# A change to a kernel

A Trainium2 kernel in raw Bass. Each change is traced through the code before it is run; then its result is given, and at the end why.

## The inputs

The reference program's inputs, by name, type and shape:

~~~text
x: float32 [4, 512, 256]
ctx_1024: float32 [4, 512, 256]
L0_xattn_wq: float32 [256, 256]
L0_xattn_bq: float32 [256]
L0_xattn_wk: float32 [256, 256]
L0_xattn_bk: float32 [256]
L0_xattn_wv: float32 [256, 256]
L0_xattn_bv: float32 [256]
L0_xattn_wo: float32 [256, 256]
L0_xattn_bo: float32 [256]
L0_ffn_routing_token: float32 [256]
L0_ffn_light_gamma: float32 [256]
L0_ffn_light_w1: float32 [256, 128]
L0_ffn_light_b1: float32 [128]
L0_ffn_light_w2: float32 [128, 256]
L0_ffn_light_b2: float32 [256]
L0_ffn_heavy_gamma: float32 [256]
L0_ffn_heavy_w1: float32 [256, 1024]
L0_ffn_heavy_b1: float32 [1024]
L0_ffn_heavy_w2: float32 [1024, 256]
L0_ffn_heavy_b2: float32 [256]
L1_xattn_W_reduce: float32 [256, 256]
L1_xattn_b_reduce: float32 [256]
L1_ffn_Wr: float32 [256, 8]
L1_ffn_router_bias: float32 [8]
L1_ffn_Wg: float32 [4, 256, 128]
L1_ffn_Wu: float32 [4, 256, 128]
L1_ffn_Wd: float32 [4, 128, 256]
L1_ffn_conv_w: float32 [4, 1, 256]
L1_ffn_conv_b: float32 [256]
L2_xattn_Wq: float32 [256, 256]
L2_xattn_Wk: float32 [256, 256]
L2_xattn_Wv: float32 [256, 256]
L2_xattn_Wp: float32 [256, 256]
L2_xattn_focusing_factor: float32 []
L2_ffn_router_w: float32 [256, 8]
L2_ffn_gate_w: float32 [8, 256, 256]
L2_ffn_up_w: float32 [8, 256, 256]
L2_ffn_down_w: float32 [8, 256, 256]
L2_ffn_shared_gate_w: float32 [256, 512]
L2_ffn_shared_up_w: float32 [256, 512]
L2_ffn_shared_down_w: float32 [512, 256]
L3_xattn_Wk1: float32 [256, 256]
L3_xattn_Wq1: float32 [256, 256]
L3_xattn_Wv1: float32 [256, 256]
L3_xattn_Wk2: float32 [256, 256]
L3_xattn_Wq2: float32 [256, 256]
L3_xattn_Wv2: float32 [256, 256]
L3_xattn_W1: float32 [256, 256]
L3_xattn_b1: float32 [256]
L3_xattn_W2: float32 [256, 256]
L3_xattn_b2: float32 [256]
L3_xattn_gamma: float32 [256]
L3_xattn_beta: float32 [256]
L3_ffn_w_gate: int32 [768, 256]
L3_ffn_w_up: int32 [768, 256]
L3_ffn_w_down: int32 [256, 768]
~~~

## The kernel

This version passes the check below. Parts that the changes do not touch are left out, as marked.

~~~python
from contextlib import ExitStack
import concourse.bass as bass
from concourse import mybir
F32 = mybir.dt.float32
BF16 = mybir.dt.bfloat16
I32 = mybir.dt.int32
ALU = mybir.AluOpType
ACT = mybir.ActivationFunctionType
AX_X = mybir.AxisListType.X
P = 128
NB, S, D = 4, 512, 256
NT = S // P
NH, DK = 16, 16
HG = 4
NG = NH // HG
BIG = 3.0e38
K_EFF = 256 * 9.0 / 8.0
TOP_HEAVY = 256
ROUNDS, ITERS = 4, 12
KEYW = 192
KEYPAD = 640
WIN = (512, 256, 288, 288)
WOFF = (0, 512, 768, 1056)
NSLOT = 2
CHUNK = 2048
WEIGHTS = [("wq", 1024), ("wk", 1024), ("wv", 512), ("wo", 512),
# ... lines 27 to 31 left out
WGROUPS = [("wq", "wo"), ("lw1", "lw2"), ("wred", "l1d"), ("w2q", "l2r"), ("k1", "f2")]
COLS = [("bq", 4), ("bk", 4), ("lgam", 2), ("hgam", 2), ("lb1", 1), ("hb1", 8), ("bred", 2),
        ("convw", 8), ("b1", 2), ("focus", 1)]
ROWS = [("bv", 256), ("bo", 256), ("lb2", 256), ("hb2", 256), ("convb", 256), ("b2", 256),
        ("gamma", 256), ("beta", 256), ("rt", 256), ("rbias", 8)]
CONST = [("rope", 512), ("fold", 128), ("ident", 128), ("gmask", 256), ("bmask", 136)]
CONSTB = [("identb", 128), ("mask0", 1344), ("band", 4 * KEYW), ("causal", 128), ("lt", 896), ("ge", 896)]
def offsets(table):
    at, out = 0, {}
    for name, n in table:
        out[name] = (at, n)
        at += n
    return out, at
def tiles_of_unit(u):
    qt = u // NG
    if qt == 0:
        return [(j,) for j in range(HG)]
    return ([None] if qt >= 2 else []) + [(0, 1), (2, 3)]
PT_TILES = [(u, heads) for u in range(NT * NG) for heads in tiles_of_unit(u)]
def psum_plan():
    out = []
    def use(key, bank):
        out.append((key, bank))
    def pair(name, banks):
        for i, bank in enumerate(banks):
            use((name, i), bank)
    for g in range(NG):
        use(("K", g), 2 + g % 2)
        use(("F", g), 4 + g % 2)
    pair("V", (6, 7))
    use("Vg", 2)
    pair("xT0", (0, 1))
    for g in range(NG):
        use(("Q", g), 3 + g % 3)
    for j in range(HG):
        use(("S", 0, j), j)
    for n, (u, heads) in enumerate(PT_TILES):
        if (n == 0 or PT_TILES[n - 1][0] != u) and u + 1 < NT * NG:
            for j in range(HG):
                use(("S", u + 1, j), j)
        use(("PT", n), 4 + n % 3)
        if n >= 2:
            plan_o(use, n - 2)
    plan_o(use, len(PT_TILES) - 2)
    plan_o(use, len(PT_TILES) - 1)
    pair("OT", (4, 5))
    pair("Y0", (0, 1))
    use("R", 2)
# ... lines 80 to 157 left out
    for key, bank in out:
        assert key not in where, key
        where[key] = (bank, count[bank])
        count[bank] += 1
    return where
def plan_o(use, n):
    u = PT_TILES[n][0]
    if u % NG == 0 and (n == 0 or PT_TILES[n - 1][0] != u):
        use(("O", u // NG), 7)
PLAN = psum_plan()
LN_INDEX = {0: 0, 1: 1, 2: 2, 3: 3, 4: 4, 5: 5, 6: 6, "6a": 7, "6b": 8, "6c": 9, 7: 10}
def network(nc, x_in, ctxT_in, ctxs_in, ctx0_in, w_in, stream_in, wint_in, cols_in, rows_in, const_in, constb_in, out):
    stack = ExitStack()
    with stack:
        def sb(name, shape, dt=F32):
            return stack.enter_context(nc.sbuf_tensor(name, shape, dt))
        def sem(name):
            return stack.enter_context(nc.semaphore(name))
# ... lines 176 to 188 left out
        def W(name, k=2):
            at, n = woff[name]
            return weights[:, at:at + n].rearrange("p (k n) -> p k n", k=k)
        def col(name, i=0):
            return cols[:, coff[name][0] + i:coff[name][0] + i + 1]
        def row(name, n=1):
            at, w = roff[name]
            r = rows[:, at:at + w]
            return r if n == 1 else r.unsqueeze(1).broadcast_to([P, n, w])
        def K(name):
            at, n = koff[name]
            return const[:, at:at + n]
        def KB(name):
            at, n = boff[name]
            return constb[:, at:at + n]
# ... lines 204 to 210 left out
        EVEN, ODD = 12288, 7168
# ... lines 212 to 214 left out
        def sm(n, shape=None):
            a = small[:, at_small[0]:at_small[0] + n]
            at_small[0] += n
            assert at_small[0] <= 512
            return a if shape is None else a.rearrange("p (a b) -> p a b", a=shape)
        class Area:
            def __init__(self, t, size):
                self.t, self.size, self.at = t, size, 0
            def take(self, n):
                a = self.t[:, self.at:self.at + n]
                self.at += n
                assert self.at <= self.size, self.at
                return a
        def v3(ap, a):
            return ap.rearrange("p (a b) -> p a b", a=a)
# ... lines 230 to 232 left out
        mv = sm(NT * 2, NT)
        var = sm(NT)
        rstd = sm(NT)
        nm = sm(8, 2)
        den = sm(NT * NH, NT)
        rden = sm(NH)
        rden4 = sm(NT)
# ... lines 240 to 268 left out
        ar = Area(even, EVEN)
        Kf = v3(ar.take(NG * S), NG)
        Qr = v3(ar.take(NG * S), NG)
        V0 = v3(ar.take(NT * D), NT)
        Vg = ar.take(D)
        probs = ar.take(2 * HG * S).rearrange("p (a b c) -> p a b c", a=2, b=HG)
        Kr = probs[:, 0]
        PTs = v3(ar.take(3 * S), 3)
        Ot = v3(ar.take(NT * D), NT)
        OT = probs[:, 0, 0:2]
        ctx0 = Ot[:, 0:2, 0:P]
        ar = Area(even, EVEN)
        kr1 = v3(ar.take(2 * KEYPAD), 2)
        P1 = v3(ar.take(NT * KEYW), NT)
        PT1 = v3(ar.take(NT * 256), NT)
        ar = Area(even, EVEN)
# ... lines 285 to 296 left out
        ar = Area(even, EVEN)
# ... lines 298 to 307 left out
        ar = Area(odd, ODD)
# ... lines 309 to 316 left out
        ar = Area(odd, ODD)
# ... lines 318 to 323 left out
        ar = Area(odd, ODD)
        sg5 = v3(ar.take(2 * S), 2)
        hid5 = ar.take(4 * S).rearrange("p (e f n) -> p e f n", e=2, f=2)
        ar = Area(odd, ODD)
# ... lines 328 to 330 left out
        ps = stack.enter_context(nc.psum_tensor("ps", [P, 8, 512], F32))
# ... lines 332 to 343 left out
        ctx_loaded = sem("ctx_loaded")
# ... lines 345 to 348 left out
        xn_ready = sem("xn_ready")
        x_biased = sem("x_biased")
        max_ready = sem("max_ready")
        global_ready = sem("global_ready")
        scol_ready = sem("scol_ready")
        rms_sum = sem("rms_sum")
        rms_ready = sem("rms_ready")
# ... lines 356 to 384 left out
        def bank(key):
            return PLAN[key][0]
        def psb(key):
            return ps[:, PLAN[key][0], :]
        def got(eng, key):
            eng.wait_ge(psum_filled[PLAN[key][0]], PLAN[key][1] + 1)
            return psb(key)
        def in_sbuf(eng, key):
            eng.wait_ge(psum_taken[PLAN[key][0]], PLAN[key][1] + 1)
        def meet(eng, b):
            eng.drain().then_inc(batch_done, 1)
            eng.wait_ge(go, b + 1)
            eng.sem_inc(passed, 1)
        block = stack.enter_context(nc.Block())
        @block.sync
        def _(sp):
            sp.dma_start(cols[:, :], cols_in).then_inc(const_loaded, 16)
            sp.dma_start(rows[:, :], rows_in).then_inc(const_loaded, 16)
            sp.dma_start(const[:, :], const_in).then_inc(const_loaded, 16)
            sp.dma_start(even[:, 0:bn], constb_in).then_inc(const_loaded, 16)
            for i, (a, z) in enumerate(WGROUPS):
                lo, hi = woff[a][0], woff[z][0] + woff[z][1]
                sp.dma_start(weights[:, lo:hi], w_in[:, lo:hi]).then_inc(w_loaded[i], 16)
            sp.dma_start(wint[:, :], wint_in).then_inc(wint_loaded, 16)
            with sp.Fori(0, NB) as b:
                sp.dma_start(x[:, :, :].rearrange("p t d -> p (t d)"),
                             x_in[bass.ds(b * P, P), :]).then_inc(x_loaded, 16)
                sp.dma_start(ctxT[:, :, :].rearrange("p t d -> p (t d)"),
                             ctxT_in[bass.ds(b * P, P), :]).then_inc(ctx_loaded, 16)
                sp.dma_start(ctxs[:, :, :].rearrange("p t d -> p (t d)"),
                             ctxs_in[bass.ds(b * P, P), :]).then_inc(ctx_loaded, 16)
                for k in range(2):
                    sp.dma_start(ctx0[:, k, :], ctx0_in[bass.ds(b * P, P), k * P:(k + 1) * P]).then_inc(ctx_loaded, 16)
                for c in range(12):
                    if c >= NSLOT:
                        got(sp, ("yh", 1) if c < 4 else ("Y5", c - 4, 1))
                    n = CHUNK if c < 2 else 1536
                    sp.dma_start(stream[:, c % NSLOT, 0:n],
                                 stream_in[c * P:(c + 1) * P, 0:n]).then_inc(chunk_loaded[c % NSLOT], 16)
                for i in range(2):
                    in_sbuf(sp, ("Y7", i))
                    sp.dma_start(out[bass.ds(b * P, P), i * 512:(i + 1) * 512],
                                 x[:, 2 * i:2 * i + 2, :].rearrange("p t d -> p (t d)")).then_inc(out_stored, 16)
                sp.wait_ge(out_stored, 32)
                sp.wait_ge(batch_done, 4)
                sp.sem_clear(range(first.num, last.num + 1))
                sp.drain().then_inc(go, 1)
        @block.gpsimd
        def _(pool):
# ... lines 434 to 438 left out
            g.memset(tb.rearrange("p t e -> p (t e)"), BIG).then_inc(setup_step, 1)
            pool.wait_ge(setup_step, 5)
            pool.wait_ge(const_loaded, 64)
            g.tensor_copy(constb[:, :], even[:, 0:bn]).then_inc(setup_done, 1)
            pool.wait_ge(wint_loaded, 16)
            g.tensor_scalar(wl3, wint[:, :], 1.0 / 127.0, None, ALU.mult).then_inc(setup_done, 1)
            pool.wait_ge(setup_done, 2)
            with pool.Fori(0, NB) as b:
                n = [0]
                def link(ins):
                    n[0] += 1
                    ins.then_inc(pool_step, 1)
                    pool.wait_ge(pool_step, n[0])
                def rstd_of(idx, eps):
                    pool.wait_ge(ln_stats, idx + 1)
                    link(g.tensor_scalar(var, mv[:, :, 1], eps, None, ALU.add))
                    g.tensor_tensor(rstd, var, mhalf, ALU.pow).then_inc(ln_rstd, 1)
                def add_row(idx, name):
                    pool.wait_ge(xn_ready, NT * (idx + 1))
                    g.tensor_tensor(x[:, :, :], x[:, :, :], row(name, NT), ALU.add).then_inc(x_biased, 1)
                rstd_of(0, 1e-5)
                add_row(0, "bo")
                for u in range(2 * NG, NT * NG):
                    for j in range(HG):
                        in_sbuf(pool, ("S", u, j))
                    g.tensor_copy(probs[:, u % 2, 0, 384:512].rearrange("p (j k) -> p j k", j=HG),
                                  probs[:, u % 2, :, 256:288]).then_inc(global_ready, 1)
                rstd_of(1, 1e-5)
                add_row(1, "lb2")
                pool.wait_ge(rms_sum, 1)
                link(g.tensor_scalar(ss, ss, 1e-24, None, ALU.max))
                link(g.tensor_tensor(rmsr, ss, mhalf, ALU.pow))
# ... lines 471 to 475 left out
                add_row(3, "convb")
                pool.wait_ge(x_biased, 3)
                pool.wait_ge(cw_ready, 1)
                link(g.tensor_tensor(c46, cw[:, :, 4], cw[:, :, 6], ALU.add))
                for t in range(NT):
# ... lines 481 to 483 left out
                    g.tensor_tensor(extra[:, t, :], pa3, x[:, t, :], ALU.add).then_inc(extra_ready, 1)
                    pool.wait_ge(extra_ready, t + 1)
                g.memset(V2[:, :, :, 128:129], 1.0).then_inc(ones_ready, 1)
                g.memset(yin[:, :, :, 16:19], 1.0).then_inc(ones_ready, 1)
# ... lines 488 to 508 left out
        def _(pe):
            T = nc.tensor
# ... lines 511 to 514 left out
            def room(key):
                if PLAN[key][1]:
                    pe.wait_ge(psum_taken[PLAN[key][0]], PLAN[key][1])
                return psb(key)
            def full(ins, key):
                ins.then_inc(psum_filled[bank(key)], 1)
            def mm(out_, lhs, rhs, ks, start=True, stop=True):
                ks = list(ks)
                for k in ks:
                    ins = T.matmul(out_, lhs(k), rhs(k), start=start and k == ks[0], stop=stop and k == ks[-1])
                return ins
            def tok(t):
                return slice(t * P, (t + 1) * P)
            def xT(s):
                a, c = room((f"xT{s}", 0)), room((f"xT{s}", 1))
                for t in range(NT):
                    pe.wait_ge(xn_ready, NT * LN_INDEX[s] + t + 1)
                    for h, o in enumerate((a, c)):
                        ins = T.transpose(o[:, tok(t)], xn[:, t, h * P:(h + 1) * P], ident)
                        if t == NT - 1:
                            full(ins, (f"xT{s}", h))
            def transposed(name, src):
                for h in range(2):
                    o = room((name, h))
                    for t in range(NT):
                        ins = T.transpose(o[:, tok(t)], src(t, h), ident)
                    full(ins, (name, h))
            def token_major(key_of, act_T, w, n=D):
                for i in range(2):
                    o = room(key_of(i))
                    for t in (2 * i, 2 * i + 1):
                        ins = mm(o[:, (t % 2) * D:(t % 2) * D + n], lambda k: act_T[:, k, tok(t)],
                                 lambda k: w[:, k, 0:n], range(2))
                    full(ins, key_of(i))
            def chan_major(key, w, c, act_T):
                full(mm(room(key), lambda k: w[:, k, c:c + P], lambda k: act_T[:, k, :], range(2)), key)
            with pe.Fori(0, NB) as b:
                pe.wait_ge(w_loaded[0], 16)
                pe.wait_ge(ctx_loaded, 64)
                for g in range(NG):
                    chan_major(("K", g), W("wk"), g * P, ctxT)
                    in_sbuf(pe, ("K", g))
                    full(T.matmul(room(("F", g)), K("fold"), Kr[:, g, :], start=True, stop=True), ("F", g))
                token_major(lambda i: ("V", i), ctxT, W("wv"))
                full(mm(room("Vg")[:, 0:D],
                        lambda k: ctx0[:, k, :],
                        lambda k: W("wv")[:, k, :], range(2)), "Vg")
                xT(0)
                in_sbuf(pe, ("xT0", 0))
                in_sbuf(pe, ("xT0", 1))
                for g in range(NG):
                    chan_major(("Q", g), W("wq"), g * P, xnT)
                for key in [("F", g) for g in range(NG)] + [("Q", g) for g in range(NG)] + [("V", 0), ("V", 1), "Vg"]:
                    in_sbuf(pe, key)
                def scores(u):
                    qt, g = divmod(u, NG)
                    outs = [room(("S", u, j)) for j in range(HG)]
                    for j, o in enumerate(outs):
                        r = slice(32 * j, 32 * j + 32)
                        q = Qr[r, g, tok(qt)]
                        k0 = max(0, qt - 1) * P
                        w = min(WIN[qt], 256) if qt else S
                        ins = T.matmul(o[:, 0:w], q, Kf[r, g, k0:k0 + w], start=True, stop=False)
                        if qt >= 2:
                            T.matmul(o[:, 256:288], q, Kf[r, g, 0:32], start=False, stop=False)
                    for j, o in enumerate(outs):
                        full(T.matmul(o[:, 0:WIN[qt]], identb, KB("mask0")[:, WOFF[qt]:WOFF[qt] + WIN[qt]],
                                      start=False, stop=True), ("S", u, j))
                def prob_T(n):
                    u, heads = PT_TILES[n]
                    qt = u // NG
                    o = room(("PT", n))
                    if heads is None:
                        pe.wait_ge(global_ready, u - 2 * NG + 1)
                        ins = T.transpose(o[:, 0:P], probs[:, u % 2, 0, 384:512], ident)
                    else:
                        blocks = NT if qt == 0 else 2
                        for i, j in enumerate(heads):
                            for c in range(blocks):
                                ins = T.transpose(o[:, (i * blocks + c) * P:(i * blocks + c + 1) * P],
                                                  probs[:, u % 2, j, tok(c)], ident)
                    full(ins, ("PT", n))
                def prob_V(n):
                    u, heads = PT_TILES[n]
                    qt, g = divmod(u, NG)
                    if ("O", qt) in PLAN and g == 0 and (n == 0 or PT_TILES[n - 1][0] != u):
                        room(("O", qt))
                    o = psb(("O", qt))
                    in_sbuf(pe, ("PT", n))
                    pt = PTs[:, n % 3, :]
                    if heads is None:
                        T.matmul(o[:, g * 64:(g + 1) * 64], pt[:, 0:P], Vg[:, g * 64:(g + 1) * 64],
                                 start=True, stop=False)
                        return
                    blocks = NT if qt == 0 else 2
                    for i, j in enumerate(heads):
                        h = g * HG + j
                        for c in range(blocks):
                            ins = T.matmul(o[:, h * DK:(h + 1) * DK],
                                           pt[:, (i * blocks + c) * P:(i * blocks + c + 1) * P],
                                           V0[:, (max(0, qt - 1) if qt else 0) + c, h * DK:(h + 1) * DK],
                                           start=(qt < 2 and c == 0),
                                           stop=(c == blocks - 1 and (qt < 2 or j == HG - 1)))
                    if g == NG - 1 and heads[-1] == HG - 1:
                        full(ins, ("O", qt))
                scores(0)
                for n, (u, heads) in enumerate(PT_TILES):
                    if n == 0 or PT_TILES[n - 1][0] != u:
                        if u + 1 < NT * NG:
                            scores(u + 1)
                        for j in range(HG):
                            in_sbuf(pe, ("S", u, j))
                    prob_T(n)
                    if n >= 2:
                        prob_V(n - 2)
                prob_V(len(PT_TILES) - 2)
                prob_V(len(PT_TILES) - 1)
                in_sbuf(pe, ("O", NT - 1))
                transposed("OT", lambda t, h: Ot[:, t, h * P:(h + 1) * P])
                in_sbuf(pe, ("OT", 0))
# ... lines 635 to 647 left out
                def heavy_w(m):
                    c = stream[:, m // 4, :]
                    return c[:, 0:1024].rearrange("p (k n) -> p k n", k=2), c[:, 1024:2048].rearrange("p (m n) -> p m n", m=4)
# ... lines 651 to 723 left out
                def router(s, w):
                    key = f"RT{s}"
                    o = room(key)
                    for t in range(NT):
                        ins = mm(o[:, t * 8:t * 8 + 8], lambda k: xnT[:, k, tok(t)], lambda k: w[:, k, :], range(2))
                    full(ins, key)
# ... lines 730 to 733 left out
                def down3(e):
                    in_sbuf(pe, ("U3", e))
                    for i in range(2):
                        o = room(("Y3", e, i))
                        for t in (2 * i, 2 * i + 1):
                            ins = T.matmul(o[:, (t % 2) * D:(t % 2 + 1) * D], hid3[:, e % 2, tok(t)],
                                           W("l1d", 4)[:, e, :], start=True, stop=True)
                        full(ins, ("Y3", e, i))
# ... lines 742 to 792 left out
                def expert_w(e, part):
                    return stream[:, e % 2, part * 512:(part + 1) * 512].rearrange("p (k n) -> p k n", k=2)
                def down5(e):
                    for f in range(2):
                        in_sbuf(pe, ("U5", e, f))
                    for i in range(2):
                        o = room(("Y5", e, i))
                        for t in (2 * i, 2 * i + 1):
                            ins = mm(o[:, (t % 2) * D:(t % 2 + 1) * D], lambda f: hid5[:, e % 2, f, tok(t)],
                                     lambda f: expert_w(e, 2)[:, f, :], range(2))
                            if t == NT - 1:
                                full(ins, ("Y5", e, i))
                        if i == 0:
                            full(ins, ("Y5", e, i))
# ... lines 807 to 885 left out
        def _(act):
            A = nc.scalar.activation
            act.wait_ge(setup_done, 1)
            act.wait_ge(const_loaded, 64)
            def taken(ins, key):
                ins.then_inc(psum_taken[bank(key)], 1)
            def copy(key, dst, src=None):
                o = got(act, key)
                taken(A(dst, o if src is None else src(o), ACT.Copy), key)
            with act.Fori(0, NB) as b:
                n_step = [0]
                def link(ins):
                    n_step[0] += 1
                    ins.then_inc(act_step, 1)
                    act.wait_ge(act_step, n_step[0])
                for g in range(NG):
                    copy(("F", g), Kf[:, g, :])
                copy(("xT0", 0), xnT[:, 0, :])
                for u in range(NT * NG):
                    qt, g = divmod(u, NG)
                    act.wait_ge(max_ready, u + 1)
                    for j in range(HG):
                        h = g * HG + j
                        taken(A(probs[:, u % 2, j, 0:WIN[qt]], psb(("S", u, j))[:, 0:WIN[qt]], ACT.Exp,
                                bias=nm[:, u % 2, j:j + 1], accum_out=den[:, qt, h:h + 1]), ("S", u, j))
                copy(("OT", 0), OT[:, 0, :])
                for t in range(NT):
                    act.wait_ge(xn_ready, NT + t + 1)
                    ins = A(hL[:, 0:D], xn[:, t, :], ACT.Square, accum_out=ss[:, t:t + 1])
# ... lines 915 to 921 left out
                def gelu(key, dst, bias):
                    o = got(act, key)
                    taken(A(dst, o, ACT.Gelu, bias=bias), key)
# ... lines 925 to 959 left out
                def focus_abs(w):
                    for i in range(2):
                        o = got(act, (w, i))
                        A(fa[:, 2 * i:2 * i + 2, :].rearrange("p t d -> p (t d)"), o, ACT.Abs, scale=0.01).then_inc(abs_ready, 1)
                def focus_rest(w, i):
                    in_sbuf(act, (w, 0))
                    in_sbuf(act, (w, 1))
                    A(fa, fb, ACT.Ln, bias=eps6).then_inc(log_ready, 1)
                    act.wait_ge(focus_in, i + 1)
                    for t in range(NT):
                        A(fb[:, t, :], fa[:, t, :], ACT.Exp, bias=fmax[:, t:t + 1],
                          accum_out=psumm[:, t:t + 1]).then_inc(focus_exp, 1)
# ... lines 972 to 999 left out
                def q_scaled(a, h):
                    o = got(act, ("Q6", a, h))
                    taken(A(Q6[:, h, :], o, ACT.Copy, scale=scale), ("Q6", a, h))
# ... lines 1003 to 1031 left out
        def _(dve):
            V = nc.vector
            dve.wait_ge(setup_done, 1)
            dve.wait_ge(const_loaded, 64)
            def taken(ins, key):
                ins.then_inc(psum_taken[bank(key)], 1)
            with dve.Fori(0, NB) as b:
                n_step = [0]
                def link(ins):
                    n_step[0] += 1
                    ins.then_inc(dve_step, 1)
                    dve.wait_ge(dve_step, n_step[0])
                def flat(ap):
                    return ap.rearrange("p t d -> p (t d)")
                def two(o):
                    return o.rearrange("p (t d) -> p t d", t=2)
                def copy(key, dst):
                    taken(V.tensor_copy(dst, got(dve, key)), key)
                def norm(s, src, dst):
                    idx = LN_INDEX[s]
                    for t in range(NT):
                        link(V.bn_stats(stats[:, t, :], src[:, t, :]))
                    for t in range(NT):
                        ins = V.bn_aggr(mv[:, t, :], stats[:, t, :])
                    ins.then_inc(ln_stats, 1)
                    dve.wait_ge(ln_rstd, idx + 1)
                    for t in range(NT):
                        V.tensor_scalar(dst[:, t, :], src[:, t, :], mv[:, t, 0:1], rstd[:, t:t + 1],
                                        ALU.subtract, ALU.mult).then_inc(xn_ready, 1)
# ... lines 1061 to 1063 left out
                for i in range(2):
                    o = got(dve, ("V", i))
                    taken(V.tensor_tensor(V0[:, 2 * i:2 * i + 2, :], two(o), row("bv", 2), ALU.add), ("V", i))
                o = got(dve, "Vg")
                link(V.tensor_tensor(Vg, o[:, 0:D], row("bv"), ALU.add))
                taken(V.tensor_tensor(Vg, Vg, K("gmask"), ALU.mult), "Vg")
                dve.wait_ge(x_loaded, 16)
                norm(0, x, xn)
                copy(("xT0", 1), xnT[:, 1, :])
                for g in range(NG):
                    o = got(dve, ("Q", g))
                    taken(V.scalar_tensor_tensor(Qr[:, g, :], o, col("bq", g), K("rope"), ALU.add, ALU.mult), ("Q", g))
                def row_max(u):
                    for j in range(HG):
                        got(dve, ("S", u, j))
                    V.reduce_max(nm[:, u % 2, :], ps[:, 0:HG, 0:WIN[u // NG]], AX_X, negate=True).then_inc(max_ready, 1)
                row_max(0)
                for n, (u, heads) in enumerate(PT_TILES):
                    qt = u // NG
                    if (n == 0 or PT_TILES[n - 1][0] != u) and u + 1 < NT * NG:
                        row_max(u + 1)
                    w = P if heads is None else S
                    o = got(dve, ("PT", n))
                    taken(V.tensor_copy(PTs[:, n % 3, 0:w], o[:, 0:w]), ("PT", n))
                    if n >= 2:
                        out_tile(dve, V, got, taken, link, n - 2, rden, den, Ot)
                out_tile(dve, V, got, taken, link, len(PT_TILES) - 2, rden, den, Ot)
                out_tile(dve, V, got, taken, link, len(PT_TILES) - 1, rden, den, Ot)
                copy(("OT", 1), OT[:, 1, :])
                dve.wait_ge(x_biased, 1)
                def add_to_x(name):
                    for i in range(2):
                        o = got(dve, (name, i))
                        xs = flat(x[:, 2 * i:2 * i + 2, :])
                        taken(V.tensor_tensor(xs, xs, o, ALU.add), (name, i))
                    in_sbuf(dve, (name, 0))
                    in_sbuf(dve, (name, 1))
# ... lines 1101 to 1182 left out
                def weighted(key_of, scalar, dst=x):
                    for i in range(2):
                        o = two(got(dve, key_of(i)))
                        for t in (2 * i, 2 * i + 1):
                            ins = V.scalar_tensor_tensor(dst[:, t, :], o[:, t % 2, :], scalar(t), dst[:, t, :],
                                                         ALU.mult, ALU.add)
                        taken(ins, key_of(i))
                    in_sbuf(dve, key_of(1))
# ... lines 1191 to 1198 left out
                def top2():
                    for t in range(NT):
                        ins = V.max(t8[:, t, :], tb[:, t, 0:8])
                    link(ins)
                    link(V.memset(t8[:, :, 2:8], BIG))
                    for t in range(NT):
                        ins = V.match_replace(tr[:, t, 0:14], t8[:, t, :], tb[:, t, 0:14], -BIG)
                    link(ins)
                    link(V.tensor_scalar(tr[:, :, 0:8], tr[:, :, 0:8], -2.9e38, None, ALU.is_le))
                    link(V.tensor_tensor(cw[:, :, 0:8], tr[:, :, 0:8], sc, ALU.mult))
# ... lines 1209 to 1224 left out
                def gated(gkey, ukey, sg, dst):
                    in_sbuf(dve, gkey)
                    o = got(dve, ukey)
                    taken(V.tensor_tensor(dst, sg, o, ALU.mult), ukey)
# ... lines 1229 to 1343 left out
                for m in range(2):
                    in_sbuf(dve, ("h6", m))
                    V.scalar_tensor_tensor(h6[:, m, :], v6[:, m, :], 0.2, v6[:, m, :], ALU.mult, ALU.max).then_inc(h6_ready, 1)
                dve.wait_ge(affine_ready, 3)
                for i in range(2):
# ... lines 1349 to 1361 left out
LOG_N_K = 0.5753641449035618
SHIFT = 20.0
EXP_SHIFT = 485165195.4097903
def out_tile(dve, V, got, taken, link, n, rden, den, Ot):
    u, heads = PT_TILES[n]
    if u % NG == NG - 1 and heads is not None and heads[-1] == HG - 1:
        qt = u // NG
        o = got(dve, ("O", qt))
        link(V.reciprocal(rden, den[:, qt, :]))
        taken(V.tensor_tensor(Ot[:, qt, :].rearrange("p (h n) -> p h n", h=NH),
                              o[:, 0:D].rearrange("p (h n) -> p h n", h=NH),
                              rden.unsqueeze(2).broadcast_to([P, NH, DK]), ALU.mult), ("O", qt))
def _constants(np):
    c = {}
    inv = (1.0 / 10000.0 ** (np.arange(0, DK, 2, dtype=np.float32) / np.float32(DK))).astype(np.float32)
    f = np.arange(S, dtype=np.float32)[:, None] * inv[None, :]
    emb = np.concatenate([f, f], 1)
    cos, sin = np.cos(emb).astype(np.float32), np.sin(emb).astype(np.float32)
    rope = np.zeros((P, S), np.float32)
    for j in range(HG):
        rope[32 * j:32 * j + 16] = cos.T
        rope[32 * j + 16:32 * j + 24] = -sin.T[0:8]
        rope[32 * j + 24:32 * j + 32] = sin.T[8:16]
    c["rope"] = rope * np.float32(0.5)
    r = np.arange(P)
    c["fold"] = ((r[:, None] // 32 == r[None] // 32) & (r[:, None] % 16 == r[None] % 16)).astype(np.float32)
    c["ident"] = np.eye(P, dtype=np.float32)
    c["gmask"] = (r[:, None] // 32 == (np.arange(D)[None] // DK) % HG).astype(np.float32)
    bm = np.zeros((P, 136), np.float32)
    bm[:, :P] = r[:, None] // DK == r[None] // DK
    bm[:, P:] = r[:, None] // DK == np.arange(8)[None]
    c["bmask"] = bm
    i = np.arange(S)[:, None]
    j = np.arange(S)[None]
    blocked = (np.abs(i - j) > 128) | (j > i)
    blocked &= ~((i < 16) | (j < 16))
    m = np.where(blocked, -1e30, 0.0)
    parts = [m[0:128], m[128:256, 0:256]]
    for qt in (2, 3):
        rows = m[qt * P:(qt + 1) * P]
        g = np.full((P, 32), -1e30)
        g[:, 0:16] = rows[:, 0:16]
        parts += [rows[:, (qt - 1) * P:(qt + 1) * P], g]
    c["mask0"] = np.concatenate(parts, 1)
    band = []
    for t in range(NT):
        q = t * P + r[:, None]
        k = t * P - 32 + np.arange(KEYW)[None]
        band.append(np.where((np.abs(q - k) <= 20) & (k >= 0) & (k < S), 0.0, -1e8))
    c["band"] = np.concatenate(band, 1)
    c["causal"] = np.where(r[None] > r[:, None], -1e30, 0.0)
    c["identb"] = np.eye(P)
    lt = (np.arange(896)[None] - 384 < r[:, None])
    c["lt"], c["ge"] = lt * 1.0, 1.0 - lt
    a = np.concatenate([c[n] for n, _ in CONST], 1).astype(np.float32)
    z = np.concatenate([c[n] for n, _ in CONSTB], 1).astype(np.float32)
    return a, z
def _layout(np, i):
    def rows_of(w):
        return w.reshape(-1, P, w.shape[1]).transpose(1, 0, 2).reshape(P, -1)
    def padded_heads(w):
        h = w.reshape((NH, DK) + w.shape[1:])
        partner = np.concatenate([h[:, 1::2], h[:, ::2]], 1)
        return np.concatenate([h, partner], 1).reshape((NH * 32,) + w.shape[1:])
    def reversed_heads(w):
        return w.reshape(NH, DK, D)[:, ::-1].reshape(D, D)
# ... lines 1428 to 1442 left out
    def expert(g, u, d):
        z = np.zeros((P, CHUNK - 1536), g.dtype)
        return np.concatenate([rows_of(g), rows_of(u), rows_of(d), z], 1)
# ... lines 1446 to 1459 left out
    ctx = i["ctx_1024"]
    shifted = np.zeros((NB, 5 * P, D), ctx.dtype)
    shifted[:, 32:32 + S] = ctx
    return {
        "x": i["x"].reshape(NB, NT, P, D).transpose(0, 2, 1, 3).reshape(NB * P, NT * D),
        "ctxT": ctx.reshape(NB, S, 2, P).transpose(0, 3, 2, 1).reshape(NB * P, 2 * S),
        "ctxs": shifted.reshape(NB, 5, P, D).transpose(0, 2, 1, 3).reshape(NB * P, 5 * D),
        "ctx0": np.tile(ctx[:, 0:32].reshape(NB, 1, 32, 2, P), (1, HG, 1, 1, 1)).transpose(0, 4, 3, 1, 2).reshape(NB * P, 2 * P),
        "weights": np.concatenate([w[n] for n, _ in WEIGHTS], 1),
        "stream": np.concatenate(chunks, 0),
        "wint": np.concatenate([rows_of(i["L3_ffn_w_gate"].T), rows_of(i["L3_ffn_w_up"].T),
# ... lines 1471 to 1474 left out
def kernel(**inputs):
# ... lines 1476 to 1481 left out
    for name, a in _layout(_np, {k: _np.asarray(v) for k, v in inputs.items()}).items():
        a = _np.ascontiguousarray(a)
        arrays[f"in_{name}"] = a
        args.append(nc.dram_tensor(f"in_{name}", a.shape, _mybir.dt.from_np(a.dtype), kind="ExternalInput").ap())
    args.append(nc.dram_tensor("out_x", (NB * P, NT * D), _mybir.dt.float32, kind="ExternalOutput").ap())
# ... lines 1487 to 1490 left out
~~~

## The check

Each version is built for the chip and then run in the instruction-level simulator with its race detector on. The run must end, and the outputs must be finite and agree with the reference within bounds. A version can fail by a data race, a semaphore race, a deadlock, NaN or inf, wrong values, a read of memory that it has not written, or a refusal by the build. The simulator fills memory that was never written with NaN and refuses most reads of bytes that still belong to an earlier tile.

## Change 1, to the kernel above

~~~diff
--- before.py
+++ after.py
@@ -34,7 +34,7 @@
         ("convw", 8), ("b1", 2), ("focus", 1)]
 ROWS = [("bv", 256), ("bo", 256), ("lb2", 256), ("hb2", 256), ("convb", 256), ("b2", 256),
         ("gamma", 256), ("beta", 256), ("rt", 256), ("rbias", 8)]
-CONST = [("rope", 512), ("fold", 128), ("ident", 128), ("gmask", 256), ("bmask", 136)]
+CONST = [("rope", 512), ("fold", 128), ("ident", 128), ("bmask", 136)]
 CONSTB = [("identb", 128), ("mask0", 1344), ("band", 4 * KEYW), ("causal", 128), ("lt", 896), ("ge", 896)]
 def offsets(table):
     at, out = 0, {}
@@ -42,12 +42,14 @@
         out[name] = (at, n)
         at += n
     return out, at
+NU = NT * NH // 2
 def tiles_of_unit(u):
-    qt = u // NG
+    qt = u // (NH // 2)
     if qt == 0:
-        return [(j,) for j in range(HG)]
-    return ([None] if qt >= 2 else []) + [(0, 1), (2, 3)]
-PT_TILES = [(u, heads) for u in range(NT * NG) for heads in tiles_of_unit(u)]
+        return [(0,), (1,)]
+    return ([None] if qt >= 2 else []) + [(0, 1)]
+PT_TILES = [(u, heads) for u in range(NU) for heads in tiles_of_unit(u)]
+UNIT_TILES = [[n for n, (v, _) in enumerate(PT_TILES) if v == u] for u in range(NU)]
 def psum_plan():
     out = []
     def use(key, bank):
@@ -59,21 +61,18 @@
         use(("K", g), 2 + g % 2)
         use(("F", g), 4 + g % 2)
     pair("V", (6, 7))
-    use("Vg", 2)
     pair("xT0", (0, 1))
     for g in range(NG):
-        use(("Q", g), 3 + g % 3)
-    for j in range(HG):
-        use(("S", 0, j), j)
-    for n, (u, heads) in enumerate(PT_TILES):
-        if (n == 0 or PT_TILES[n - 1][0] != u) and u + 1 < NT * NG:
-            for j in range(HG):
-                use(("S", u + 1, j), j)
-        use(("PT", n), 4 + n % 3)
-        if n >= 2:
-            plan_o(use, n - 2)
-    plan_o(use, len(PT_TILES) - 2)
-    plan_o(use, len(PT_TILES) - 1)
+        use(("Q", g), 2 + g % 2)
+    for u in range(NU + 2):
+        if u >= 3 and (u - 3) % (NH // 2) == 0:
+            use(("O", (u - 3) // (NH // 2)), 7)
+        if 2 <= u:
+            for n in UNIT_TILES[u - 2]:
+                use(("PT", n), 4 + n % 3)
+        if u < NU:
+            for j in range(2):
+                use(("S", u, j), 2 * (u % 2) + j)
     pair("OT", (4, 5))
     pair("Y0", (0, 1))
     use("R", 2)
@@ -160,13 +159,9 @@
         where[key] = (bank, count[bank])
         count[bank] += 1
     return where
-def plan_o(use, n):
-    u = PT_TILES[n][0]
-    if u % NG == 0 and (n == 0 or PT_TILES[n - 1][0] != u):
-        use(("O", u // NG), 7)
 PLAN = psum_plan()
 LN_INDEX = {0: 0, 1: 1, 2: 2, 3: 3, 4: 4, 5: 5, 6: 6, "6a": 7, "6b": 8, "6c": 9, 7: 10}
-def network(nc, x_in, ctxT_in, ctxs_in, ctx0_in, w_in, stream_in, wint_in, cols_in, rows_in, const_in, constb_in, out):
+def network(nc, x_in, ctxT_in, ctxs_in, w_in, stream_in, wint_in, cols_in, rows_in, const_in, constb_in, out):
     stack = ExitStack()
     with stack:
         def sb(name, shape, dt=F32):
@@ -233,7 +228,7 @@
         mv = sm(NT * 2, NT)
         var = sm(NT)
         rstd = sm(NT)
-        nm = sm(8, 2)
+        nm = sm(4, 2)
         den = sm(NT * NH, NT)
         rden = sm(NH)
         rden4 = sm(NT)
@@ -270,13 +265,11 @@
         Kf = v3(ar.take(NG * S), NG)
         Qr = v3(ar.take(NG * S), NG)
         V0 = v3(ar.take(NT * D), NT)
-        Vg = ar.take(D)
-        probs = ar.take(2 * HG * S).rearrange("p (a b c) -> p a b c", a=2, b=HG)
-        Kr = probs[:, 0]
+        probs = ar.take(4 * S).rearrange("p (a b c) -> p a b c", a=2, b=2)
+        Kr = probs.rearrange("p a b c -> p (a b) c")
         PTs = v3(ar.take(3 * S), 3)
         Ot = v3(ar.take(NT * D), NT)
-        OT = probs[:, 0, 0:2]
-        ctx0 = Ot[:, 0:2, 0:P]
+        OT = probs[:, 0]
         ar = Area(even, EVEN)
         kr1 = v3(ar.take(2 * KEYPAD), 2)
         P1 = v3(ar.take(NT * KEYW), NT)
@@ -349,7 +342,6 @@
         xn_ready = sem("xn_ready")
         x_biased = sem("x_biased")
         max_ready = sem("max_ready")
-        global_ready = sem("global_ready")
         scol_ready = sem("scol_ready")
         rms_sum = sem("rms_sum")
         rms_ready = sem("rms_ready")
@@ -413,8 +405,6 @@
                              ctxT_in[bass.ds(b * P, P), :]).then_inc(ctx_loaded, 16)
                 sp.dma_start(ctxs[:, :, :].rearrange("p t d -> p (t d)"),
                              ctxs_in[bass.ds(b * P, P), :]).then_inc(ctx_loaded, 16)
-                for k in range(2):
-                    sp.dma_start(ctx0[:, k, :], ctx0_in[bass.ds(b * P, P), k * P:(k + 1) * P]).then_inc(ctx_loaded, 16)
                 for c in range(12):
                     if c >= NSLOT:
                         got(sp, ("yh", 1) if c < 4 else ("Y5", c - 4, 1))
@@ -458,11 +448,6 @@
                     g.tensor_tensor(x[:, :, :], x[:, :, :], row(name, NT), ALU.add).then_inc(x_biased, 1)
                 rstd_of(0, 1e-5)
                 add_row(0, "bo")
-                for u in range(2 * NG, NT * NG):
-                    for j in range(HG):
-                        in_sbuf(pool, ("S", u, j))
-                    g.tensor_copy(probs[:, u % 2, 0, 384:512].rearrange("p (j k) -> p j k", j=HG),
-                                  probs[:, u % 2, :, 256:288]).then_inc(global_ready, 1)
                 rstd_of(1, 1e-5)
                 add_row(1, "lb2")
                 pool.wait_ge(rms_sum, 1)
@@ -550,31 +535,29 @@
                 full(mm(room(key), lambda k: w[:, k, c:c + P], lambda k: act_T[:, k, :], range(2)), key)
             with pe.Fori(0, NB) as b:
                 pe.wait_ge(w_loaded[0], 16)
-                pe.wait_ge(ctx_loaded, 64)
+                pe.wait_ge(ctx_loaded, 32)
                 for g in range(NG):
                     chan_major(("K", g), W("wk"), g * P, ctxT)
                     in_sbuf(pe, ("K", g))
                     full(T.matmul(room(("F", g)), K("fold"), Kr[:, g, :], start=True, stop=True), ("F", g))
                 token_major(lambda i: ("V", i), ctxT, W("wv"))
-                full(mm(room("Vg")[:, 0:D],
-                        lambda k: ctx0[:, k, :],
-                        lambda k: W("wv")[:, k, :], range(2)), "Vg")
                 xT(0)
                 in_sbuf(pe, ("xT0", 0))
                 in_sbuf(pe, ("xT0", 1))
                 for g in range(NG):
                     chan_major(("Q", g), W("wq"), g * P, xnT)
-                for key in [("F", g) for g in range(NG)] + [("Q", g) for g in range(NG)] + [("V", 0), ("V", 1), "Vg"]:
+                for key in [("F", g) for g in range(NG)] + [("Q", g) for g in range(NG)] + [("V", 0), ("V", 1)]:
                     in_sbuf(pe, key)
                 def scores(u):
-                    qt, g = divmod(u, NG)
-                    outs = [room(("S", u, j)) for j in range(HG)]
+                    qt, hp = divmod(u, NH // 2)
+                    outs = [room(("S", u, j)) for j in range(2)]
                     for j, o in enumerate(outs):
-                        r = slice(32 * j, 32 * j + 32)
+                        g, i = divmod(2 * hp + j, HG)
+                        r = slice(32 * i, 32 * i + 32)
                         q = Qr[r, g, tok(qt)]
                         k0 = max(0, qt - 1) * P
                         w = min(WIN[qt], 256) if qt else S
-                        ins = T.matmul(o[:, 0:w], q, Kf[r, g, k0:k0 + w], start=True, stop=False)
+                        T.matmul(o[:, 0:w], q, Kf[r, g, k0:k0 + w], start=True, stop=False)
                         if qt >= 2:
                             T.matmul(o[:, 256:288], q, Kf[r, g, 0:32], start=False, stop=False)
                     for j, o in enumerate(outs):
@@ -582,53 +565,46 @@
                                       start=False, stop=True), ("S", u, j))
                 def prob_T(n):
                     u, heads = PT_TILES[n]
-                    qt = u // NG
                     o = room(("PT", n))
                     if heads is None:
-                        pe.wait_ge(global_ready, u - 2 * NG + 1)
-                        ins = T.transpose(o[:, 0:P], probs[:, u % 2, 0, 384:512], ident)
+                        for j in range(2):
+                            ins = T.transpose(o[0:32, tok(j)], probs[:, u % 2, j, 256:288], ident)
                     else:
-                        blocks = NT if qt == 0 else 2
+                        blocks = NT if u < NH // 2 else 2
                         for i, j in enumerate(heads):
                             for c in range(blocks):
-                                ins = T.transpose(o[:, (i * blocks + c) * P:(i * blocks + c + 1) * P],
-                                                  probs[:, u % 2, j, tok(c)], ident)
+                                ins = T.transpose(o[:, tok(i * blocks + c)], probs[:, u % 2, j, tok(c)], ident)
                     full(ins, ("PT", n))
-                def prob_V(n):
-                    u, heads = PT_TILES[n]
-                    qt, g = divmod(u, NG)
-                    if ("O", qt) in PLAN and g == 0 and (n == 0 or PT_TILES[n - 1][0] != u):
-                        room(("O", qt))
-                    o = psb(("O", qt))
-                    in_sbuf(pe, ("PT", n))
-                    pt = PTs[:, n % 3, :]
-                    if heads is None:
-                        T.matmul(o[:, g * 64:(g + 1) * 64], pt[:, 0:P], Vg[:, g * 64:(g + 1) * 64],
-                                 start=True, stop=False)
-                        return
+                def prob_V(u):
+                    qt, hp = divmod(u, NH // 2)
+                    o = room(("O", qt)) if hp == 0 else psb(("O", qt))
+                    for n in UNIT_TILES[u]:
+                        in_sbuf(pe, ("PT", n))
                     blocks = NT if qt == 0 else 2
-                    for i, j in enumerate(heads):
-                        h = g * HG + j
+                    for j in range(2):
+                        h = 2 * hp + j
+                        oh = o[:, h * DK:(h + 1) * DK]
+                        if qt >= 2:
+                            T.matmul(oh, PTs[0:32, UNIT_TILES[u][0] % 3, tok(j)], V0[0:32, 0, h * DK:(h + 1) * DK],
+                                     start=True, stop=False)
+                        n = UNIT_TILES[u][j if qt == 0 else -1]
                         for c in range(blocks):
-                            ins = T.matmul(o[:, h * DK:(h + 1) * DK],
-                                           pt[:, (i * blocks + c) * P:(i * blocks + c + 1) * P],
-                                           V0[:, (max(0, qt - 1) if qt else 0) + c, h * DK:(h + 1) * DK],
-                                           start=(qt < 2 and c == 0),
-                                           stop=(c == blocks - 1 and (qt < 2 or j == HG - 1)))
-                    if g == NG - 1 and heads[-1] == HG - 1:
+                            ins = T.matmul(oh, PTs[:, n % 3, tok(c if qt == 0 else j * blocks + c)],
+                                           V0[:, max(0, qt - 1) + c, h * DK:(h + 1) * DK],
+                                           start=(qt < 2 and c == 0), stop=(c == blocks - 1))
+                    if hp == NH // 2 - 1:
                         full(ins, ("O", qt))
-                scores(0)
-                for n, (u, heads) in enumerate(PT_TILES):
-                    if n == 0 or PT_TILES[n - 1][0] != u:
-                        if u + 1 < NT * NG:
-                            scores(u + 1)
-                        for j in range(HG):
-                            in_sbuf(pe, ("S", u, j))
-                    prob_T(n)
-                    if n >= 2:
-                        prob_V(n - 2)
-                prob_V(len(PT_TILES) - 2)
-                prob_V(len(PT_TILES) - 1)
+                for u in range(NU + 2):
+                    if u >= 3:
+                        prob_V(u - 3)
+                    if u >= 2:
+                        for j in range(2):
+                            in_sbuf(pe, ("S", u - 2, j))
+                        for n in UNIT_TILES[u - 2]:
+                            prob_T(n)
+                    if u < NU:
+                        scores(u)
+                prob_V(NU - 1)
                 in_sbuf(pe, ("O", NT - 1))
                 transposed("OT", lambda t, h: Ot[:, t, h * P:(h + 1) * P])
                 in_sbuf(pe, ("OT", 0))
@@ -901,13 +877,21 @@
                 for g in range(NG):
                     copy(("F", g), Kf[:, g, :])
                 copy(("xT0", 0), xnT[:, 0, :])
-                for u in range(NT * NG):
-                    qt, g = divmod(u, NG)
+                def global_tile(u):
+                    n = UNIT_TILES[u][0]
+                    if PT_TILES[n][1] is None:
+                        o = got(act, ("PT", n))
+                        taken(A(PTs[0:32, n % 3, 0:2 * P], o[0:32, 0:2 * P], ACT.Copy), ("PT", n))
+                for u in range(NU):
+                    qt, hp = divmod(u, NH // 2)
                     act.wait_ge(max_ready, u + 1)
-                    for j in range(HG):
-                        h = g * HG + j
+                    for j in range(2):
+                        h = 2 * hp + j
                         taken(A(probs[:, u % 2, j, 0:WIN[qt]], psb(("S", u, j))[:, 0:WIN[qt]], ACT.Exp,
                                 bias=nm[:, u % 2, j:j + 1], accum_out=den[:, qt, h:h + 1]), ("S", u, j))
+                    if u >= 1:
+                        global_tile(u - 1)
+                global_tile(NU - 1)
                 copy(("OT", 0), OT[:, 0, :])
                 for t in range(NT):
                     act.wait_ge(xn_ready, NT + t + 1)
@@ -1064,9 +1048,6 @@
                 for i in range(2):
                     o = got(dve, ("V", i))
                     taken(V.tensor_tensor(V0[:, 2 * i:2 * i + 2, :], two(o), row("bv", 2), ALU.add), ("V", i))
-                o = got(dve, "Vg")
-                link(V.tensor_tensor(Vg, o[:, 0:D], row("bv"), ALU.add))
-                taken(V.tensor_tensor(Vg, Vg, K("gmask"), ALU.mult), "Vg")
                 dve.wait_ge(x_loaded, 16)
                 norm(0, x, xn)
                 copy(("xT0", 1), xnT[:, 1, :])
@@ -1074,21 +1055,27 @@
                     o = got(dve, ("Q", g))
                     taken(V.scalar_tensor_tensor(Qr[:, g, :], o, col("bq", g), K("rope"), ALU.add, ALU.mult), ("Q", g))
                 def row_max(u):
-                    for j in range(HG):
+                    for j in range(2):
                         got(dve, ("S", u, j))
-                    V.reduce_max(nm[:, u % 2, :], ps[:, 0:HG, 0:WIN[u // NG]], AX_X, negate=True).then_inc(max_ready, 1)
-                row_max(0)
-                for n, (u, heads) in enumerate(PT_TILES):
-                    qt = u // NG
-                    if (n == 0 or PT_TILES[n - 1][0] != u) and u + 1 < NT * NG:
-                        row_max(u + 1)
-                    w = P if heads is None else S
-                    o = got(dve, ("PT", n))
-                    taken(V.tensor_copy(PTs[:, n % 3, 0:w], o[:, 0:w]), ("PT", n))
-                    if n >= 2:
-                        out_tile(dve, V, got, taken, link, n - 2, rden, den, Ot)
-                out_tile(dve, V, got, taken, link, len(PT_TILES) - 2, rden, den, Ot)
-                out_tile(dve, V, got, taken, link, len(PT_TILES) - 1, rden, den, Ot)
+                    V.reduce_max(nm[:, u % 2, :], ps[:, 2 * (u % 2):2 * (u % 2) + 2, 0:WIN[u // (NH // 2)]], AX_X,
+                                 negate=True).then_inc(max_ready, 1)
+                def out_tile(qt):
+                    o = got(dve, ("O", qt))
+                    link(V.reciprocal(rden, den[:, qt, :]))
+                    taken(V.tensor_tensor(Ot[:, qt, :].rearrange("p (h n) -> p h n", h=NH),
+                                          o[:, 0:D].rearrange("p (h n) -> p h n", h=NH),
+                                          rden.unsqueeze(2).broadcast_to([P, NH, DK]), ALU.mult), ("O", qt))
+                for u in range(NU + 2):
+                    if u > 3 and (u - 3) % (NH // 2) == 0:
+                        out_tile((u - 3) // (NH // 2) - 1)
+                    if u >= 2:
+                        for n in UNIT_TILES[u - 2]:
+                            if PT_TILES[n][1] is not None:
+                                o = got(dve, ("PT", n))
+                                taken(V.tensor_copy(PTs[:, n % 3, :], o), ("PT", n))
+                    if u < NU:
+                        row_max(u)
+                out_tile(NT - 1)
                 copy(("OT", 1), OT[:, 1, :])
                 dve.wait_ge(x_biased, 1)
                 def add_to_x(name):
@@ -1362,15 +1349,6 @@
 LOG_N_K = 0.5753641449035618
 SHIFT = 20.0
 EXP_SHIFT = 485165195.4097903
-def out_tile(dve, V, got, taken, link, n, rden, den, Ot):
-    u, heads = PT_TILES[n]
-    if u % NG == NG - 1 and heads is not None and heads[-1] == HG - 1:
-        qt = u // NG
-        o = got(dve, ("O", qt))
-        link(V.reciprocal(rden, den[:, qt, :]))
-        taken(V.tensor_tensor(Ot[:, qt, :].rearrange("p (h n) -> p h n", h=NH),
-                              o[:, 0:D].rearrange("p (h n) -> p h n", h=NH),
-                              rden.unsqueeze(2).broadcast_to([P, NH, DK]), ALU.mult), ("O", qt))
 def _constants(np):
     c = {}
     inv = (1.0 / 10000.0 ** (np.arange(0, DK, 2, dtype=np.float32) / np.float32(DK))).astype(np.float32)
@@ -1386,7 +1364,6 @@
     r = np.arange(P)
     c["fold"] = ((r[:, None] // 32 == r[None] // 32) & (r[:, None] % 16 == r[None] % 16)).astype(np.float32)
     c["ident"] = np.eye(P, dtype=np.float32)
-    c["gmask"] = (r[:, None] // 32 == (np.arange(D)[None] // DK) % HG).astype(np.float32)
     bm = np.zeros((P, 136), np.float32)
     bm[:, :P] = r[:, None] // DK == r[None] // DK
     bm[:, P:] = r[:, None] // DK == np.arange(8)[None]
@@ -1464,7 +1441,6 @@
         "x": i["x"].reshape(NB, NT, P, D).transpose(0, 2, 1, 3).reshape(NB * P, NT * D),
         "ctxT": ctx.reshape(NB, S, 2, P).transpose(0, 3, 2, 1).reshape(NB * P, 2 * S),
         "ctxs": shifted.reshape(NB, 5, P, D).transpose(0, 2, 1, 3).reshape(NB * P, 5 * D),
-        "ctx0": np.tile(ctx[:, 0:32].reshape(NB, 1, 32, 2, P), (1, HG, 1, 1, 1)).transpose(0, 4, 3, 1, 2).reshape(NB * P, 2 * P),
         "weights": np.concatenate([w[n] for n, _ in WEIGHTS], 1),
         "stream": np.concatenate(chunks, 0),
         "wint": np.concatenate([rows_of(i["L3_ffn_w_gate"].T), rows_of(i["L3_ffn_w_up"].T),
~~~

### Trace

1. Hunks in order.
 - `CONST` drops `gmask`; later offsets come from `offsets`.
 - New `NU = NT * NH // 2` = 32 units of two heads; `tiles_of_unit` and `PT_TILES` are recut, and `UNIT_TILES` is new.
 - `psum_plan`: no `Vg`; Q on banks 2 and 3; S on `2 * (u % 2) + j`; PT on 4..6; O on 7. `plan_o` is removed.
 - `network`, `_layout` and the SP loop lose `ctx0`; `ctx_loaded` target 64 becomes 32.
 - `nm` is 2x2; `Vg` is gone; `probs` is 2x2x512; `Kr` and `OT` are re-viewed.
 - `global_ready` and the Pool copy loop are removed.
 - PE: `scores`, `prob_T`, `prob_V` and the loop are rewritten.
 - ACT: two exps per unit, plus `global_tile`.
 - DVE: no `Vg`; new `row_max`, inner `out_tile`, and loop.

2. Constants and inputs. `c["gmask"]` goes together with its `CONST` entry, and the concatenation runs over `CONST`. Its one printed reader, the `Vg` multiply, is removed too. `ctx0` leaves the parameter list and the dict at the same position, between `ctxs` and `weights`. The arguments still line up.

3. `ctx_loaded`. SP now issues two DMAs of 16 each, so the total is 32, and PE waits for 32, the full count of both. No printed line waits on it for more. Omitted lines cannot be checked.

4. Units. For u in 0..7 there are tiles (0,) and (1,); for 8..15 one tile (0,1); for 16..31 None and (0,1). PT numbers: 0..15, 16..23, 24..55. PE at trip u does `prob_V(u-3)`, `prob_T` of unit u-2, then `scores(u)`. The plan at trip u does O when (u-3)%8 is 0, PT of u-2, then S of u. `room(("O", qt))` runs when hp is 0, so at trips 3, 11, 19 and 27, the plan's trips. The counts match the issue order.

5. Setup banks. K and then Q use 2 and 3. Q2's `room` waits for Q0's take, a DVE op that depends only on Q0. S(0) takes banks 0 and 1 after xT0; S(1) takes 2 and 3 after Q2 and Q3. PT0 on bank 4 follows F, and O0 on bank 7 follows V1. Each earlier occupant has an increment; the K taker lies in omitted lines, and its key is unchanged.

6. `probs` reuse: may exp(u) overwrite slot u%2 while `prob_T` of unit u-2 reads it? ACT waits `max_ready` u+1; `row_max(u)` waits for both S(u) fills; those matmuls are issued after `prob_T` of unit u-2. The Trainium skill (TensorE) states that matmuls start and complete in program order. The transposes have therefore finished. Trip 2 shows it: transposes of unit 0, `scores(2)`, max, exp into slot 0.

7. `nm` reuse: `row_max(2)` overwrites half 0, read by exp(0). S(2)'s fills waited in `room` for both takes of S(0), which are on the exps themselves. Closed. Shapes: output [P,2], input [P,2,WIN], reduced along X; u=1 reads banks 2..3, u=31 likewise.

8. PT rooms and PTs slots. At PE trip 20, unit 18 has tiles 28 and 29, needing takes of 25 (unit 16) and 26 (unit 17, None). Tile 26 is taken by ACT's `global_tile(17)`, run after exp(18). Exp(18) needs only `scores(18)`, issued at trip 18. Slots 28%3=1 and 29%3=2 were read by `prob_V(16)` and `prob_V(17)`, at trips 19 and 20, ahead of the new transposes. The copies wait for the fills of those transposes, so the overwrite is ordered. With two tiles per unit in qt 0 the distance is the same; in qt 1 it is longer.

9. Can two engines' increments on `psum_taken[4..6]` meet the wrong wait? On one bank, the fill of tile n+3 waits in `room` for tile n's take, and its own take waits for that fill. Increments are a chain whichever engine makes them, and each wait names its place in it.

10. Deadlock around the first None tile. ACT at u=17 does exp(17), then waits for tile 24, made at PE trip 18. That trip first needs `prob_V(15)`, whose tile DVE copied at its trip 17, and takes of S(16), done. `room` for tile 24 (tile 21) and for 25 (tile 22) also holds. PE then issues `scores(18)`; DVE trip 18 copies tile 25 and runs `row_max(18)`; ACT goes on. No cycle.

11. Deadlock around O. PE trip 11 waits for the take of O0. DVE does `out_tile(0)` at the head of its trip 11; trip 10 before it needs `prob_T` of unit 8 and `scores(10)`, issued at PE trip 10. O0 was filled by `prob_V(7)` in that trip too. The later turns are 19 and 27. At the end, `prob_V(31)` needs `global_tile(NU - 1)` and DVE's trip 33, neither waiting on O3; `out_tile(3)` follows the fill.

12. PSUM content. None tile: a [128,32] source gives [32,128], at columns 0..127 and 128..255 of partitions 0..31; ACT copies exactly `o[0:32, 0:2 * P]`, and `prob_V` reads only `PTs[0:32, ...]`. A pair tile is 2x2 blocks and a qt 0 tile 4 blocks, so all 512 columns that DVE copies are written.

13. Accumulation in bank 7. `start=True` per head clears written-bits across the bank, as the Trainium skill's PSUM page states. Does that spoil a sibling? Each head runs start through its last block before the next starts, and finished data stays. For qt 2 and 3 the 32-row matmul starts and the two others add; for qt 0 and 1, c=0 starts. A K=32 matmul sits among K=128 ones in one bank: the skill's collision concerns different row tiles, and the full-array matmul shares row group 0 with the 32-row one, so the two do not form disjoint tiles.

14. Values. Keys 0..31 meet V0 rows 0..31 of tile 0, with bias `bv` in V0; mask columns 16..31 are -1e30, so their exps vanish. Blocks: V0 index `max(0, qt - 1) + c` gives 0..3, 0..1, 1..2, 2..3, matching k0. Head rows `divmod(2 * hp + j, HG)` give g and 32-row slice; `den` uses the same h. The replicated `Vg` and its mask become unnecessary.

15. Memory. Layer 0 takes 2048+2048+1024+2048+1536+1024 = 9728 of 12288. Kf, Qr and V0 keep their offsets, and the printed overlay ends at 3072, inside Kf and Qr. `Kr` has four 512 slabs; exp(0) comes after every F matmul. `OT` lies in slot 0, last read by `prob_T` of unit 30, before the OT fills. Other overlays are omitted.

16. Removed waits. The Pool loop took its `in_sbuf` waits away; `rstd_of(1)` next waits for `ln_stats` 2, made by DVE after attention. `den` is complete at `out_tile`: O's fill depends on all sixteen heads' exps through the PT tiles. `reciprocal` is linked before its reader.

17. Weighing. The riskiest new access is the PTs slot that ACT writes for the None tile while DVE writes others; `room(("PT", n))` and `prob_V` ahead of `prob_T` close it. No fault follows from the printed lines. What remains is an unseen wait on `ctx_loaded` or an unseen overlay. The forecast is a pass.

Verdict before the run: it passes the check (chance of passing: 86 in 100).

### Result

The version passed the check.

## Why change 1 passed

A near version deadlocked:

~~~text
DeadlockException: Deadlock detected!
simulate(): machine quiescent with 31 timeline(s) still parked — deadlock:
  core 0 I-141: parked on SemWait { wait: SyncWait { sync_type: semaphore, id: 133, ant_name: Some("ln_stats"), wait_mode: sem_ge_imm, wait_value: Some(2), wait_reg: None }, receive_overhead_ns: 35 }
  core 0 I-2256: parked on SemWait { wait: SyncWait { sync_type: semaphore, id: 137, ant_name: Some("max_ready"), wait_mode: sem_ge_imm, wait_value: Some(12), wait_reg: None }, receive_overhead_ns: 8 }
[cut]
~~~

From that version to this one:

~~~diff
--- before.py
+++ after.py
@@ -1067,4 +1067,6 @@
                                           rden.unsqueeze(2).broadcast_to([P, NH, DK]), ALU.mult), ("O", qt))
                 for u in range(NU + 2):
+                    if u > 3 and (u - 3) % (NH // 2) == 0:
+                        out_tile((u - 3) // (NH // 2) - 1)
                     if u >= 2:
                         for n in UNIT_TILES[u - 2]:
@@ -1074,6 +1076,4 @@
                     if u < NU:
                         row_max(u)
-                    if u >= 4 and (u - 4) % (NH // 2) == NH // 2 - 1:
-                        out_tile((u - 4) // (NH // 2))
                 out_tile(NT - 1)
                 copy(("OT", 1), OT[:, 1, :])
~~~

The weakest place is the turn of bank 7 from one query tile to the next. PE at trip 11 runs `prob_V(8)`, whose `room(("O", qt))` waits for the take of O0. Only then does PE issue `prob_T` of unit 9 and `scores(11)`. The take of O0 must therefore not stand behind anything DVE gets from that PE trip.

`if u > 3 and (u - 3) % (NH // 2) == 0:` puts `out_tile(0)` at the head of DVE trip 11, before the copies of unit 9's tile and `row_max(11)`. O0 itself was filled by `prob_V(7)` in PE trip 10. Trips 19 and 27 repeat this for O1 and O2.

The near version called `out_tile(0)` at the end of trip 11. DVE then needed tile 17 of unit 9 first, PE needed O0's take first, and neither could move. The message fits: `max_ready` 12 is ACT's wait for unit 11, the maximum DVE never reached; `ln_stats` 2 is Pool's `rstd_of(1, 1e-5)`, downstream. The PE and DVE waits are cut from the message, so that pair comes from the code. The deciding rule is each engine's program order with its semaphore waits, read from the code.

The trace in hindsight. Step 11 decided it: it placed `out_tile(0)` at the head of DVE trip 11, and listed only work of PE trip 10 before it. That is the line the near version lacked.

Step 8 is false in "Exp(18) needs only `scores(18)`". Exp(18) waits for `max_ready` 19, so also for `row_max(18)`, which follows DVE's copy of tile 25; ACT's `global_tile(16)`, on tile 24, comes first too. Both tiles are made at PE trip 18, so its conclusion stands.

The pass settles, for the simulator, the doubts that steps 3 and 15 left to omitted lines: other waits on `ctx_loaded` and the other overlays. Step 5's K taker also lay there. How mixed row heights in bank 7 behave on a chip (step 13) is not run.

To carry over. When a software-pipelined loop on two engines is recut, check for each reused PSUM bank that the consumer's take is issued before that engine waits for anything the producer issues after its wait for that take.
